# A change to a kernel

A Trainium2 kernel in raw Bass. Each change is traced through the code before it is run; then its result is given, and at the end why.

## The inputs

From the reference program:

~~~python
kernel_name = 'mk_gnn_resnorm_d1_gnn_r8_b0dc7f'
_drawn_inputs = setup_inputs
def setup_inputs(seed: int=0):
    np.random.seed(seed)
    _w = jnp.asarray
    def _rec_inputs():
        import jax
        import jax.numpy as jnp
        _gk = jax.random.key(seed)
        x = -0.000202 + 1 * jax.random.normal(jax.random.fold_in(_gk, 1), (12500, 64), jnp.float32)
        src = jax.random.randint(jax.random.fold_in(_gk, 2), (200000,), 0, 12500, jnp.int32)
        dst = jax.random.randint(jax.random.fold_in(_gk, 3), (200000,), 0, 12500, jnp.int32)
        _o = jnp.argsort(dst, stable=True)
        src = src[_o]
        dst = dst[_o]
        return (x, src, dst)
    x, src, dst = _rec_inputs()
    def _L0_gnn_setup():
        import jax, jax.numpy as jnp
        import numpy as np
        N_NODES = 12500
        N_EDGES = 150000
        HID = 64
        N_LAYERS = 3
        GAMMA = -0.45
        ZETA = 1.05
        key = jax.random.key(seed)
        ks = jax.random.split(key, 8)
        s = 0.05
        return {'features': jax.random.normal(ks[0], (N_NODES, HID), jnp.float32), 'nb_W': jax.random.normal(ks[1], (N_LAYERS, HID, HID), jnp.float32) * s, 'nb_b': jnp.zeros((N_LAYERS, HID), jnp.float32), 'self_W': jax.random.normal(ks[2], (N_LAYERS, HID, HID), jnp.float32) * s, 'self_b': jnp.zeros((N_LAYERS, HID), jnp.float32), 'att1_W': jax.random.normal(ks[3], (N_LAYERS, 2 * HID, HID), jnp.float32) * s, 'att1_b': jnp.zeros((N_LAYERS, HID), jnp.float32), 'att2_W': jax.random.normal(ks[4], (N_LAYERS, HID, 1), jnp.float32) * s, 'att2_b': jnp.zeros((N_LAYERS, 1), jnp.float32), 'row': jax.random.randint(ks[5], (N_EDGES,), 0, N_NODES, jnp.int32), 'col': jax.random.randint(ks[6], (N_EDGES,), 0, N_NODES, jnp.int32)}
    _L0_gnn_all = _L0_gnn_setup()
    _L0_gnn_in = {k: v for k, v in _L0_gnn_all.items() if k in ('nb_W', 'nb_b', 'self_W', 'self_b', 'att1_W', 'att1_b', 'att2_W', 'att2_b')}
    del _L0_gnn_all
    return {'x': x, 'src': src, 'dst': dst, 'L0_gnn_nb_W': _L0_gnn_in['nb_W'], 'L0_gnn_nb_b': _L0_gnn_in['nb_b'], 'L0_gnn_self_W': _L0_gnn_in['self_W'], 'L0_gnn_self_b': _L0_gnn_in['self_b'], 'L0_gnn_att1_W': _L0_gnn_in['att1_W'], 'L0_gnn_att1_b': _L0_gnn_in['att1_b'], 'L0_gnn_att2_W': _L0_gnn_in['att2_W'], 'L0_gnn_att2_b': _L0_gnn_in['att2_b']}
def setup_inputs(seed=0):
    import zlib
    import numpy as np
    out = dict(_drawn_inputs(seed))
    spreads = {'L0_gnn_nb_b': (0.0, 0.8),
     'L0_gnn_self_b': (0.0, 0.8),
     'L0_gnn_att1_b': (0.0, 0.8),
     'L0_gnn_att2_b': (0.0, 0.8)}
    factors = {'L0_gnn_nb_W': 8.0, 'L0_gnn_self_W': 8.0, 'L0_gnn_att1_W': 8.0, 'L0_gnn_att2_W': 8.0}
    for name, (base, spread) in spreads.items():
        noise = np.random.default_rng([zlib.crc32(name.encode()), seed]).standard_normal(out[name].shape)
        drawn = base * np.exp(spread * noise) if base else spread * noise
        out[name] = jnp.asarray(drawn.astype(out[name].dtype))
    for name, factor in factors.items():
        out[name] = (out[name] * factor).astype(out[name].dtype)
    return out
~~~

## The kernel

This version passes the check below. Parts that the changes do not touch are left out, as marked.

~~~python
import math
from contextlib import ExitStack
import concourse.bass as bass
from concourse import mybir
F32 = mybir.dt.float32
BF16 = mybir.dt.bfloat16
I32 = mybir.dt.int32
ALU = mybir.AluOpType
ACT = mybir.ActivationFunctionType
AX = mybir.AxisListType
ds = bass.ds
GAMMA, ZETA = -0.45, 1.05
PARTS = 128
# ... lines 14 to 16 left out
    def __init__(self, sem, base=0):
        self.sem, self.base, self.n = sem, base, 0
# ... lines 19 to 23 left out
def build(nc, x, src, dst, nb_W, nb_b, self_W, self_b, att1_W, att1_b, att2_W, att2_b, out):
    NODES, HID = x.shape
    EDGES = src.shape[0]
    LAYERS = nb_W.shape[0]
    U = 8
    GRP = 4
    BLOCKS = ceil_div(NODES, PARTS)
    NODE_STEPS = ceil_div(BLOCKS, 2 * GRP)
    NB = NODE_STEPS * 2 * GRP
# ... lines 33 to 40 left out
    QUADS = TILES // (4 * U)
# ... lines 42 to 47 left out
    BASE = 1 << 30
    COL_AT, BLOCK_AT = 8, 22
    HI_AT = COL_AT + LANE_BITS
    LAST_KEY = BASE | NONE << BLOCK_AT | PARTS
# ... lines 52 to 59 stand in the diff
    PICKS = SLOTS // 2
    CHUNK = PICKS // 3
    assert RUNS // (SLOTS + 1) <= GROUPS - QUADS and COLS == 2 * GROUP_EDGES and GROUPS % 2 == 0
    FAR = 200
    HIST_STEPS = ceil_div(BLOCKS, 2)
# ... lines 65 to 75 left out
    ctx = ExitStack()
    with ctx:
        def sb(name, shape, dt):
            return ctx.enter_context(nc.sbuf_tensor(name, shape, dt))
        def sem(name):
            return ctx.enter_context(nc.semaphore(name))
        def two(name):
            return [sem(f"{name}{h}") for h in range(2)]
        def four(name):
            return [sem(f"{name}{h}") for h in range(4)]
        qx_table = nc.dram_tensor("qx_table", (TABLE, 2 * HID), F32, kind="Internal").ap()
        y_table = nc.dram_tensor("y_table", (TABLE, HID), F32, kind="Internal").ap()
        kept_x = nc.dram_tensor("kept_x", (3 * QUADS * PARTS, U * HID), F32, kind="Internal").ap()
        col_rows = nc.dram_tensor("col_rows", (COLS, PARTS), BF16, kind="Internal").ap()
# ... lines 90 to 96 stand in the diff
        qx_rows = qx_table.rearrange("(p b) d -> p b d", p=PARTS)
        iota_i = sb("iota_i", [PARTS, PARTS], I32)
        iota_b = sb("iota_b", [PARTS, PARTS], BF16)
        iota_f = sb("iota_f", [PARTS, PARTS], F32)
        part_i = sb("part_i", [PARTS, 1], I32)
        part_f = sb("part_f", [PARTS, 1], F32)
        last_key = sb("last_key", [PARTS, 1], F32)
        ident_b = sb("ident_b", [PARTS, PARTS], BF16)
        ident_f = sb("ident_f", [PARTS, PARTS], F32)
        zeros_b = sb("zeros_b", [PARTS, 512], BF16)
        odd = sb("odd", [PARTS, 4], F32)
        odd_i = sb("odd_i", [PARTS, 1], I32)
        eps = sb("eps", [PARTS, 1], F32)
        one = sb("one", [PARTS, 1], F32)
# ... lines 111 to 117 stand in the diff
        d3 = sb("d3", [PARTS, 3, NB], BF16)
        rows_sum = sb("rows_sum", [PARTS, NB], F32)
        stat = sb("stat", [PARTS, 4, NB], F32)
# ... lines 121 to 145 left out
        picked_rows = [words[:, 3 * COLS // 2:3 * COLS // 2 + CHUNK * PARTS],
                       words[:, 3 * COLS // 2 + CHUNK * PARTS:3 * COLS // 2 + 2 * CHUNK * PARTS],
                       acc_flat[:, 3 * (TILES + AHEAD):3 * (TILES + AHEAD) + CHUNK * PARTS].bitcast(I32)]
        part_at = sb("part_at", [PARTS, 2], I32)
# ... lines 150 to 159 stand in the diff
        w_cur = sb("w_cur", [PARTS, 2, PARTS], F32)
        bias_cur = sb("bias_cur", [PARTS, 2], F32)
        a1_cur = sb("a1_cur", [PARTS, 2, PARTS], F32)
        b1_cur = sb("b1_cur", [PARTS, HID], F32)
# ... lines 164 to 169 left out
        onehot_t = ring("onehot_t", [PARTS, U, PARTS], F32)
# ... lines 171 to 174 left out
        hidden = ring("hidden", [PARTS, U, HID], F32)
# ... lines 176 to 186 left out
        spare = onehots[:, :, :].rearrange("p k m -> p (k m)").bitcast(F32)
        k_hot = [sb("k_hot0", [PARTS, U, PARTS], F32), in_p3([U, PARTS], F32),
                 spare[:, 0:U * PARTS].rearrange("p (k m) -> p k m", m=PARTS)]
        g_x = spare[:, U * PARTS:U * PARTS + U * HID].rearrange("p (k d) -> p k d", d=HID)
        got = ring("got", [PARTS, U, 2 * HID], F32) + [g_hot, k_hot[0]]
        picked = in_p3([U, NB], F32)
        k_x = [sb("k_x0", [PARTS, U, HID], F32), sb("k_x1", [PARTS, U, HID], F32), in_p3([U, HID], F32)]
        look_new = [k_x[c][:, :, :].rearrange("p k d -> p (k d)").bitcast(BF16) for c in range(2)]
# ... lines 195 to 219 stand in the diff
        s_iota, s_const, s_open = sem("s_iota"), sem("s_const"), sem("s_open")
        s_chain, s_hits, s_hitsum = sem("s_chain"), two("s_hits"), two("s_hitsum")
        s_hist, s_tiles, s_need = sem("s_hist"), sem("s_tiles"), sem("s_need")
# ... lines 223 to 229 stand in the diff
        a_got, a_add, a_kept, a_idx = ([sem(f"{name}{c}") for c in range(3)] for name in ("a_got", "a_add", "a_kept", "a_idx"))
        s_ranked, s_kk, s_place, s_scat, s_perm = sem("s_ranked"), sem("s_kk"), sem("s_place"), sem("s_scat"), sem("s_perm")
        s_nodes, s_nodest, s_slots, s_slotst, s_pickin, s_unpacked = (
            sem("s_nodes"), sem("s_nodest"), sem("s_slots"), sem("s_slotst"), sem("s_pickin"), sem("s_unpacked"))
        s_picked, s_lanes, s_lanest = [sem(f"s_picked{c}") for c in range(3)], sem("s_lanes"), sem("s_lanest")
        w_in, x_in, x_made, x_used = sem("w_in"), [sem(f"x_in{c}") for c in range(3)], sem("x_made"), two("x_used")
        a_hot, a_tr, a_trc, a_p, a_sum, a_sig, a_m3, a_row = (
            sem("a_hot"), sem("a_tr"), sem("a_trc"), sem("a_p"),
            sem("a_sum"), sem("a_sig"), sem("a_m3"), sem("a_row"))
        a_ch = sem("a_ch")
        m_rows, m_ch, m_sqrt, m_d, m_y, m_yst = (
            sem("m_rows"), sem("m_ch"), sem("m_sqrt"), sem("m_d"), sem("m_y"), sem("m_yst"))
        g_idx, g_got, g_w, g_o, g_acc = two("g_idx"), two("g_got"), sem("g_w"), sem("g_o"), sem("g_acc")
        a_colin, a_look, a_lookst, k_lookin, k_xin, k_o = (
            [sem(f"{name}{c}") for c in range(3)] for name in ("a_colin", "a_look", "a_lookst", "k_lookin", "k_xin", "k_o"))
        t_zero, a_hotst = sem("t_zero"), [sem(f"a_hotst{c}") for c in range(3)]
        k_hotin, k_cast = ([sem(f"{name}{c}") for c in range(3)] for name in ("k_hotin", "k_cast"))
# ... lines 247 to 257 left out
        def of_step(s):
            return slice(s * 2 * GRP, (s + 1) * 2 * GRP) if isinstance(s, int) else ds(s * 2 * GRP, 2 * GRP)
        def stores(l, s):
            b, j = s
            return l * (NODE_STEPS // 4 + (j < NODE_STEPS % 4)) + b
        def node_done(l, k, s):
            return l * (2 * NODE_STEPS) + (s + (k * NODE_STEPS + 1))
# ... lines 265 to 282 left out
        block = ctx.enter_context(nc.Block())
        @block.sync
        def _(sp):
            def load(to, of):
                loads[0] += 16
                sp.dma_start(to, of).then_inc(s_load, 16)
            sp.wait_ge(s_open, 1)
            for to, of, signal in ((row_in, src, s_rows), (col_in, dst, s_load)):
                sp.dma_start(to[:, 0:EC], of[0:EC * PARTS].rearrange("(p c) -> p c", c=EC)).then_inc(signal, 16)
                if EREST:
                    sp.dma_start(to[0:EREST, EC:EC + 1],
                                 of[EC * PARTS:EDGES].rearrange("(p c) -> p c", c=1)).then_inc(signal, 16)
            loads[0] += ROW_LOADS
# ... lines 296 to 305 stand in the diff
                        load(bias_all[half, l, 0:1], self_b[l].rearrange("(p c) -> p c", c=1))
                        load(bias_all[half, l, 1:2], nb_b[l].rearrange("(p c) -> p c", c=1))
            load(b1_all[:, :, :], att1_b.partition_broadcast(PARTS))
            load(a2_all[:, :, :], att2_W.rearrange("l k o -> l (k o)").partition_broadcast(PARTS))
# ... lines 310 to 313 left out
            sp.dma_start(node_rows.rearrange("(p t) e -> p (t e)", p=PARTS), sorted_of.bitcast(I32)).then_inc(s_nodest, 16)
            sp.wait_ge(s_lo, 1)
# ... lines 316 to 322 stand in the diff
                             pick_rows_of[:, 1, h * PICKS:(h + 1) * PICKS]).then_inc(s_pickin, 16)
            for i in range(2):
                for half in (slice(0, 512), slice(512, U * PARTS)):
# ... lines 326 to 335 left out
            sp.wait_ge(t_table, 16)
            sp.wait_ge(t_zero, 96)
# ... lines 338 to 343 stand in the diff
                    sp.wait_ge(n_xs, l * NODE_STEPS + (s + 1))
                    sp.sem_inc(sp_go, 1)
                    sp.dma_start(qx_rows[:, of_step(s), :], got[j][:, :, :]).then_inc(n_qst[j], 16)
# ... lines 347 to 351 left out
                def load_columns(b, i):
                    c = i % 3
                    if not isinstance(b, int):
                        sp.wait_ge(a_lookst[c], (l * QUADS + (b + (i // 3))) * 16)
                        sp.sem_inc(sp_go, 1)
# ... lines 357 to 453 left out
        def _(pool):
# ... lines 455 to 466 left out
            for i in range(PICKS):
                pool.indirect_dma_start(
                    picked_rows[i // CHUNK][:, i % CHUNK * PARTS:(i % CHUNK + 1) * PARTS], None, node_rows,
                    bass.IndirectOffsetOnAxis(ap=pick_row[:, i:i + 1], axis=0)
# ... lines 471 to 484 stand in the diff
                    for j in range(4):
                        take_x(b * 4 + j, b, j)
                for s in range(NODE_STEPS // 4 * 4, NODE_STEPS):
                    take_x(s, s // 4, s % 4)
                for j in range(4):
                    pool.wait_ge(n_qst[j], stores(l + 1, (0, j)) * 16)
                pool.sem_inc(pool_go, 1)
                with pool.Fori(0, QUADS) as b:
                    for j in range(3):
                        pool.wait_ge(a_idx[j], l * (QUADS + 1) + (b + 1))
                        pool.sem_inc(pool_go, 1)
# ... lines 496 to 517 left out
        def _(pe):
            mm = nc.tensor.matmul
            turn = nc.tensor.transpose
            def plus(to, lhsT, rhs):
                return mm(to, lhsT, rhs, start=False, stop=True, skip_group_check=True)
            pe.wait_ge(s_const, 1)
            mm(bank[5][:, :], zeros_b[:, 0:PARTS], zeros_b[:, :], start=True, stop=True, skip_group_check=True)
            with pe.Fori(0, HIST_STEPS) as b:
                for h in range(2):
                    pe.wait_ge(s_hits[h], b + 1)
                    for at in range(0, ECOLS, 512):
                        w = min(512, ECOLS - at)
                        last = plus(bank[5][:, 0:w], band[:, ds(b * 2 + (PARTS - 2 * HIST_STEPS + h), PARTS)],
                                    hits[h][:, at:at + w])
# ... lines 532 to 538 stand in the diff
                if n == TURNS - 1:
                    pe.wait_ge(s_ranked, 1)
                    for h in range(2):
                        last = turn(bank[7][:, h * PARTS:(h + 1) * PARTS], other[:, h * PARTS:(h + 1) * PARTS], ident_f[:, :])
                    last.then_inc(s_kk, 1)
                    of = other
                    pe.wait_ge(s_perm, 16)
                    pe.wait_ge(s_lo, 1)
                for c in range(COLS // PARTS):
                    last = turn(bank[c // 4][:, (c % 4) * PARTS:(c % 4 + 1) * PARTS],
                                of[:, c * PARTS:(c + 1) * PARTS], ident_f[:, :])
                    if c % 4 == 3:
# ... lines 551 to 557 stand in the diff
                    pe.wait_ge(n_x, l * NODE_STEPS + (s + 1))
                    if not isinstance(s, int) or s >= 2:
                        pe.wait_ge(n_xtc, l * NODE_STEPS + (s - 1))
                    for i in range(GRP):
                        last = turn(bank[h][:, i * PARTS:(i + 1) * PARTS],
                                    x_cur[:, s * (2 * GRP) + 2 * i:s * (2 * GRP) + 2 * i + 2, :].rearrange("p b d -> p (b d)"), ident_f[:, :])
                    last.then_inc(n_xt, 1)
                def first_product(k, s, h):
                    pe.wait_ge(n_xtc, l * NODE_STEPS + (s + 1))
                    if k or not isinstance(s, int) or s >= 2:
                        pe.wait_ge(n_fc, node_done(l, k, s) - 2)
                    mm(bank[2 + h][:, :], w_cur[:, k, :], p_all[:, of_step(s), :].rearrange("p b d -> p (b d)"),
                       start=True, stop=True).then_inc(n_f, 1)
                def second_product(k, s, h):
                    pe.wait_ge(n_fc, node_done(l, k, s))
                    if k or not isinstance(s, int) or s >= 2:
                        pe.wait_ge(n_q, node_done(l, k, s) - 2)
                    for i in range(GRP):
                        last = mm(bank[4 + h][:, i * PARTS:(i + 1) * PARTS], f_t[h][:, i * PARTS:(i + 1) * PARTS],
                                  a1_cur[:, k, :], start=True, stop=True)
                    last.then_inc(n_pq, 1)
                def node_step(k, s, h, ahead):
                    if ahead > 1 and k == 0:
                        turn_nodes(s + 2, h)
                    if ahead > 0:
                        first_product(k, s + 1, 1 - h)
# ... lines 584 to 589 stand in the diff
                    node_step(0, s, s % 2, NODE_STEPS - 1 - s)
                first_product(1, 0, NODE_STEPS % 2)
                with pe.Fori(0, NODE_STEPS // 2) as b:
# ... lines 593 to 598 left out
                def turn_hot(j, g):
                    pe.wait_ge(a_hot, l * (GROUPS + 2) + (g + 1))
                    pe.wait_ge(a_trc, l * (GROUPS + 2) + g)
                    for k in range(U):
                        last = turn(bank_t[:, k, :], hot[j][:, k, :], ident_b[:, :])
                    last.then_inc(a_tr, 1)
                def clear(to):
                    return mm(to[:, :], zeros_b[:, 0:PARTS], zeros_b[:, :], start=True, stop=True, skip_group_check=True)
                def row_terms(h, g, *read):
# ... lines 608 to 611 left out
                        pe.wait_ge(*read)
                    for k in range(U):
                        p_block = p_all[:, ds(ids[k], 1), :].rearrange("p o d -> p (o d)")
# ... lines 615 to 639 stand in the diff
                turn_hot(1, 1)
                with pe.Fori(0, QUADS) as b:
                    for j in range(4):
# ... lines 643 to 646 left out
                        else:
                            row_terms(1 - j % 2, g + 1, a_sum, l * GROUPS + g)
# ... lines 649 to 655 stand in the diff
                        pe.wait_ge(a_m3, l * GROUPS + (g + 1))
                        for k in range(U):
                            last = plus(bank_r[:, ds(at[k] * 4, 3)], hot[j][:, k, :], mask3[j % 2][:, k, :])
                        last.then_inc(a_row, 1)
                plus(bank_r[:, 0:4], zeros_b[:, 0:PARTS], zeros_b[:, 0:4]).then_inc(m_rows, 1)
                def pick_rows(b, i):
                    k = b * 3 + i
                    pe.wait_ge(k_lookin[i % 3], ringed(l, b, i) * 16)
                    for q in range(2):
# ... lines 665 to 667 left out
                        for e in range(U // 2):
                            for s in range(3):
                                last = mm(bank_d[n % 3][:, e, 0:NB], look_t[i % 3][:, q * (U // 2) + e, :],
                                          d3[:, s, :], start=(s == 0), stop=(s == 2))
                        last.then_inc(k_rows, 1)
                def load_spots(g):
                    pe.load(spot, spot_of[0:1, ds(g * U, U)])
                def sum_edges(to, hot, rows, there, ready, half, after):
                    clear(to)
                    pe.wait_ge(*there)
                    for k in range(U):
                        at = pe.snap(spot[k], min_val=0, max_val=U - 1)
                        if k % (U // 2) == 0:
                            pe.wait_ge(ready, half + (k // (U // 2) + 1))
                        last = plus(to[:, ds(at * HID, HID)], hot[:, k, :], rows[:, k, 0:HID])
# ... lines 683 to 689 left out
                with pe.Fori(0, QUADS) as b:
                    m = l * QUADS + b
                    for i in range(3):
# ... lines 693 to 698 left out
                        if i == 1:
                            pe.wait_ge(g_acc, m)
                            sum_edges(bank[3], g_hot, g_x, (g_w, m + 1), g_xs, m * 2, b * 4 + 2).then_inc(g_o, 1)
                pe.sem_inc(pe_go, 1)
        @block.scalar
        def _(act):
            a = nc.scalar
            for n in range(TURNS):
                for q in (0, 2):
                    act.wait_ge(s_turn, 4 * n + q + 1)
                    a.copy(turned_to(n, q), turned_out(n, q)).then_inc(s_even, 1)
            act.wait_ge(s_edges, 1)
            with act.Fori(0, LAYERS) as l:
                def keep_nodes(s, h):
                    act.wait_ge(n_xt, l * NODE_STEPS + (s + 1))
                    a.copy(p_all[:, of_step(s), :].rearrange("p b d -> p (b d)"), bank[h][:, :]).then_inc(n_xtc, 1)
                def hide(k, s, h):
                    act.wait_ge(n_f, node_done(l, k, s))
# ... lines 717 to 726 stand in the diff
                    if k:
                        for j in range(3):
# ... lines 729 to 741 stand in the diff
                    a.copy(onehot_t[h][:, :, :], bank_t).then_inc(a_trc, 1)
                def make_look(b, j):
                    act.wait_ge(a_colin[j], ringed(l, b, j) * 16)
# ... lines 745 to 750 stand in the diff
                    for j in range(4):
                        g = b * 4 + j
# ... lines 753 to 757 left out
                        if j > 0:
                            to = j - 1
                            act.wait_ge(a_add[to], l * QUADS + (b + 1))
                            act.wait_ge(a_kept[to], (l * QUADS + (b + 1)) * 16)
                            a.copy(index[to][:, :], col_id[:, ds((g + 3) * U, U)]).then_inc(a_idx[to], 1)
                act.wait_ge(m_ch, l * 7 + 2)
                a.activation(stat[:, 0, :], rows_sum[:, :], ACT.Sqrt).then_inc(m_sqrt, 1)
                for j in range(2):
                    act.wait_ge(a_idx[j], (l + 1) * (QUADS + 1))
                    a.copy(index[j][:, :], col_id[:, (4 * j + 3) * U:(4 * j + 4) * U]).then_inc(g_idx[j], 1)
                def scale_rows(to, rows, by, signal):
                    for k in range(U):
                        last = a.activation(to[:, k, 0:HID], rows[:, k, 0:HID], ACT.Copy, scale=by(k))
# ... lines 771 to 782 left out
                with act.Fori(0, B_BODIES) as b:
                    for i in range(6):
# ... lines 785 to 794 left out
                        a.copy(index[j][:, :], col_id[:, ds((b * 8 + (4 * j + 11)) * U, U)]).then_inc(g_idx[j], 1)
                        cast_hot(b * 2, i + 1)
            for c in range(PIECES):
                some = piece(c)
                act.wait_ge(f_mid, c + 1)
                a.activation(acc[:, some, :], total[:, some, :], ACT.Square).then_inc(f_sq, 1)
                act.wait_ge(f_var, c + 1)
                a.activation(stat[:, 2, some], stat[:, 1, some], ACT.Sqrt, bias=eps[:, :],
                             scale=1.0 / HID).then_inc(f_sqrt, 1)
        @block.vector
        def _(dve):
# ... lines 806 to 808 left out
            def link(instruction, steps=None):
                (steps or c).mark(instruction)
                (steps or c).wait(dve)
# ... lines 812 to 819 stand in the diff
            v.memset(band[:, 0:PARTS - 1], 0.0)
            v.memset(band[:, PARTS - 1:PARTS], 1.0)
# ... lines 822 to 851 left out
            with dve.Fori(0, HIST_STEPS) as b:
                for h in range(2):
                    dve.wait_ge(s_hitsum[h], b)
                    v.tensor_scalar(hits[h], bucket, down[:, ds(b * 2 + (PARTS - 2 * HIST_STEPS + h), 1)], None,
                                    ALU.is_equal).then_inc(s_hits[h], 1)
# ... lines 857 to 866 left out
            link(v.tensor_reduce(cnt[:, 0:1], bank[5][:, :], AX.X, ALU.add))
            link(v.tensor_scalar(cnt_i[:, 0:1], cnt[:, 0:1], float(PARTS - 1), None, ALU.add))
            link(v.tensor_scalar(cnt_i[:, 1:2], cnt_i[:, 0:1], shift, None, ALU.logical_shift_right))
# ... lines 870 to 876 stand in the diff
            def build_onehot(to, of):
                wide = [PARTS, U, PARTS]
                return v.tensor_tensor(to[:, :, :], iota_b[:, :].unsqueeze(1).to_broadcast(wide),
# ... lines 880 to 883 left out
            def stage(n, bit):
                of, to = (keys[(n + h) % 2].rearrange("p (n two m) -> p n two m", two=2, m=1 << bit) for h in range(2))
# ... lines 886 to 889 left out
            def take_turned(n):
                for q in (1, 3):
                    dve.wait_ge(s_turn, 4 * n + q + 1)
                    last = v.tensor_copy(turned_to(n, q), turned_out(n, q)).then_inc(s_odd, 1)
# ... lines 894 to 897 left out
            for k in range(1, COL_BITS + 1):
# ... lines 899 to 903 left out
                elif k < COL_BITS:
                    half = keys[n % 2].rearrange("p (h m) -> p h m", h=2)
# ... lines 906 to 963 left out
            link(v.tensor_tensor(pair[0], run_by, run_start, ALU.mult))
            for r in range(ROUNDS):
                eight = picks[:, 0, r * U:(r + 1) * U]
# ... lines 967 to 973 stand in the diff
            link(v.tensor_scalar(at, number, LANE_BITS, None, ALU.logical_shift_right))
            link(v.tensor_scalar(at, at, -1.0, float(GROUP_EDGES), ALU.mult, ALU.add))
# ... lines 976 to 989 stand in the diff
            dve.wait_ge(s_nodest, 16)
            v.tensor_scalar(lane_row, lane_keys, 2 * PARTS - 1, None, ALU.bitwise_and)
# ... lines 992 to 995 left out
            v.tensor_scalar(pick_row, pick_in, 8, None, ALU.logical_shift_right).then_inc(s_unpacked, 1)
# ... lines 997 to 1010 left out
            for part in range(3):
                dve.wait_ge(s_picked[part], 16 * CHUNK)
                v.tensor_tensor(lanes_out[part].rearrange("p (i e) -> p i e", e=PARTS),
                                picked_rows[part].rearrange("p (i e) -> p i e", e=PARTS),
                                pick_base[:, part * CHUNK:(part + 1) * CHUNK].unsqueeze(2).to_broadcast(picked_wide),
                                ALU.subtract).then_inc(s_lanes, 1)
            dve.wait_ge(t_table, 16)
            dve.wait_ge(s_lanes, 3)
            dve.sem_inc(s_edges, 1)
            dve.wait_ge(s_edges, 1)
            k_blk, g_blk = dve.alloc_register("k_blk"), dve.alloc_register("g_blk")
            with dve.Fori(0, LAYERS) as l:
                for cur, every in ((b1_cur, b1_all), (a2_cur, a2_all)):
                    v.tensor_copy(cur[:, :], every[:, ds(l, 1), :].rearrange("p o d -> p (o d)"))
                v.tensor_copy(b2_cur[:, :], b2_all[:, ds(l, 1)]).then_inc(l_end, 1)
# ... lines 1026 to 1033 stand in the diff
                                    b1_cur[:, :].unsqueeze(1).to_broadcast([PARTS, 2 * GRP, HID]), ALU.add).then_inc(n_q, 1)
                    v.tensor_tensor(total[:, of_step(s), :], total[:, of_step(s), :], x_cur[:, of_step(s), :], ALU.add)
                with dve.Fori(0, NODE_STEPS // 4) as b:
# ... lines 1037 to 1041 left out
                dve.wait_ge(n_x, (l + 1) * NODE_STEPS)
                dve.sem_inc(dve_go, 1)
# ... lines 1044 to 1048 left out
                def build_hot(j, g, summed_up, stored):
                    dve.wait_ge(a_row, l * (GROUPS + 1) + summed_up)
                    if j < 3:
                        dve.wait_ge(a_hotst[j], (l * QUADS + stored) * 16)
                    build_onehot(hot[j], row_lo[:, ds(g * U, U)]).then_inc(a_hot, 1)
                def build_slots(b, r):
# ... lines 1055 to 1063 stand in the diff
                for g in range(2):
                    build_hot(g, g, 0, 0)
                with dve.Fori(0, QUADS) as b:
                    for j in range(4):
                        h = j % 2
                        g = b * 4 + j
                        at = g * U
# ... lines 1071 to 1077 left out
                        terms = bank_p[h]
                        if j < 3:
                            dve.wait_ge(a_got[j], (l * QUADS + (b + 1)) * GOT)
# ... lines 1081 to 1087 stand in the diff
                        link(v.tensor_reduce(sm[:, 0, :], hidden[h][:, :, :], AX.X, ALU.add), e)
                        if j < 3:
                            build_slots(b, 3 * j + 2)
# ... lines 1091 to 1101 left out
                        v.tensor_tensor(m3[:, :, 2], sm[:, 4, :], m3[:, :, 1], ALU.subtract).then_inc(a_m3, 1)
# ... lines 1103 to 1115 left out
                def look_up(i, k, at):
                    for q in range(2):
# ... lines 1118 to 1120 left out
                        for e in range(q * (U // 2), (q + 1) * (U // 2)):
                            last = v.scalar_tensor_tensor(
# ... lines 1123 to 1150 left out
                with dve.Fori(0, B_BODIES) as b:
                    for i in range(6):
                        k = b * 6 + i
                        at, next_at = look_step(b, i) * U, look_step(b, i + 1) * U
# ... lines 1155 to 1211 left out
~~~

## The check

Each version is built for the chip and then run in the instruction-level simulator with its race detector on. The run must end, and the outputs must be finite and agree with the reference within bounds. A version can fail by a data race, a semaphore race, a deadlock, NaN or inf, wrong values, a read of memory that it has not written, or a refusal by the build. The simulator fills memory that was never written with NaN and refuses most reads of bytes that still belong to an earlier tile. The race detector takes semaphore waits and drains, with what follows from them, as order. Queue order serves between TensorE's matmuls and transposes, except in the row-tile case below; on another engine it does not order a compute instruction's write after an earlier compute instruction's read, whatever the distance. It also counts as data races, when nothing orders them, two engines on one PSUM bank and 32-partition quadrant, reads included; two matmuls from different row tiles of one tiling mode into one bank and quadrant; and two Pool instructions in which different Q7 cores both read or both write the same 16 partitions, the cores being counted from each operand's start partition. A wait on an engine's compute instruction covers its earlier compute instructions. Most reads of SBUF or PSUM bytes last written under another tensor's name are refused, padding included.

## Change 1, to the kernel above

~~~diff
--- before.py
+++ after.py
@@ -52,8 +52,9 @@
     assert ECOLS + BLOCKS <= COLS and TILES + AHEAD <= COLS and NODES < 1 << BLOCK_AT - COL_AT and BLOCKS < NONE
     ROUNDS = 9
     SLOTS = ROUNDS * U
-    SLOT_BITS, PER_WORD = 10, 3
-    WORDS = SLOTS // PER_WORD
+    PARTS_OF = 3
+    Q_BYTES = PARTS_OF * HID * 2
+    OUT_COLS = 256
     RUNS = TILES + BLOCKS * (BLOCKS - 1)
     ALL_GROUPS = 2 * PARTS
     GROUP_EDGES = U * PARTS
@@ -90,7 +91,7 @@
         sorted_keys = nc.dram_tensor("sorted_keys", (ALL_GROUPS, GROUP_EDGES), F32, kind="Internal").ap()
         node_rows = nc.dram_tensor("node_rows", (COLS, PARTS), I32, kind="Internal").ap()
         pick_rows_of = nc.dram_tensor("pick_rows_of", (PARTS // 2, 2, SLOTS), I32, kind="Internal").ap()
-        slot_words = nc.dram_tensor("slot_words", (PARTS // 2, 2, WORDS), I32, kind="Internal").ap()
+        slot_words = nc.dram_tensor("slot_words", (PARTS // 2, 2, 2 * SLOTS), I32, kind="Internal").ap()
         slot_lanes = nc.dram_tensor("slot_lanes", (PARTS // 2 * SLOTS, PARTS), BF16, kind="Internal").ap()
         row_hot = nc.dram_tensor("row_hot", ((3 * QUADS + 1) * PARTS, U * PARTS), BF16, kind="Internal").ap()
         look_hot = nc.dram_tensor("look_hot", ((K_STEPS + 2) * PARTS, U * PARTS), BF16, kind="Internal").ap()
@@ -111,7 +112,10 @@
         minus_part = sb("minus_part", [PARTS, 1], F32)
         x_cur = sb("x_cur", [PARTS, NB, HID], F32)
         total = sb("total", [PARTS, NB, HID], F32)
-        acc = sb("acc", [PARTS, NB + U, HID], F32)
+        acc_q3 = sb("acc_q3", [PARTS, NB * PARTS_OF * HID // 2], F32)
+        acc = acc_q3[:, 0:(NB + U) * HID].rearrange("p (b d) -> p b d", d=HID)
+        q3 = acc_q3[:, :].bitcast(BF16).rearrange("p (b s d) -> p b s d", s=PARTS_OF, d=HID)
+        q3_bytes = acc_q3[:, :].bitcast(mybir.dt.uint8)
         p_all = sb("p_all", [PARTS, NB, HID], F32)
         p3 = p_all[:, :, :].rearrange("p b d -> p (b d)").bitcast(BF16)
         d_node = sb("d_node", [PARTS, NB], F32)
@@ -150,10 +154,7 @@
         group_i = sb("group_i", [PARTS, 2], I32)
         ranks = sb("ranks", [PARTS, 9, 2], F32)
         ranks_i = sb("ranks_i", [PARTS, 3, 2], I32)
-        q_res = acc[:, 0:NB, :]
-        w_all = sb("w_all", [PARTS, LAYERS, 2, PARTS], F32)
         bias_all = sb("bias_all", [PARTS, LAYERS, 2], F32)
-        a1_all = sb("a1_all", [PARTS, LAYERS, 2, PARTS], F32)
         b1_all = sb("b1_all", [PARTS, LAYERS, HID], F32)
         a2_all = sb("a2_all", [PARTS, LAYERS, HID], F32)
         b2_all = sb("b2_all", [PARTS, LAYERS], F32)
@@ -195,25 +196,32 @@
         look_new.append(sb("look_new2", [PARTS, U * PARTS], BF16)[:, :])
         hot_in = [look_new[2]] + [sb(f"hot_in{c}", [PARTS, U * PARTS], BF16)[:, :] for c in (1, 2)]
         slot_in = [hot_in[1], hot_in[2], sb("slot_in2", [PARTS, U * PARTS], BF16)[:, :]]
-        slot_hot = [k_hot[0], sb("slot_hot1", [PARTS, U, PARTS], F32)]
-        slot_word = sb("slot_word", [1, WORDS], I32)
+        slot_hot = [k_hot[0][:, :, :].rearrange("p k m -> p (k m)").bitcast(BF16)[:, h * U * PARTS:(h + 1) * U * PARTS]
+                    for h in range(2)]
+        slot_word = sb("slot_word", [1, 2 * SLOTS], I32)
+        q_rest = [onehot_t[j // 2][:, :, :].rearrange("p k m -> p (k m)")[:, j % 2 * 512:(j % 2 + 1) * 512]
+                  .rearrange("p (b d) -> p b d", d=HID) for j in range(4)]
         iota_e, run_by = (onehot_t[h][:, :, :].rearrange("p k m -> p (k m)") for h in range(2))
         iota_e = iota_e.bitcast(I32)
         picks = spare[:, 0:8 * SLOTS].rearrange("p (k s) -> p k s", s=SLOTS)
         picks_i = picks.bitcast(I32)
-        packed = spare[:, 8 * SLOTS:8 * SLOTS + WORDS].bitcast(I32)
-        pick_in, pick_row, pick_base = (spare[:, 9 * SLOTS + k * PICKS:9 * SLOTS + (k + 1) * PICKS].bitcast(I32)
+        slot_at = spare[:, 8 * SLOTS:10 * SLOTS].bitcast(I32)
+        pick_in, pick_row, pick_base = (spare[:, 10 * SLOTS + k * PICKS:10 * SLOTS + (k + 1) * PICKS].bitcast(I32)
                                         for k in range(3))
         lanes_out = [t.bitcast(BF16)[:, 0:CHUNK * PARTS] for t in (iota_e, run_by)]
         lanes_out.append(onehots[:, 2 * U:4 * U, :].rearrange("p k m -> p (k m)")[:, 0:CHUNK * PARTS])
         f_t = [hidden[h][:, :, :].rearrange("p k d -> p (k d)") for h in range(2)]
         cnt = sb("cnt", [PARTS, 4], F32)
         cnt_i = sb("cnt_i", [PARTS, 2], I32)
-        cnt_w = sb("cnt_w", [PARTS, PARTS], F32)
-        bank = [ctx.enter_context(nc.psum_tensor(f"bank{i}", [PARTS, 512], F32)) for i in range(8)]
+        cnt_w = hidden[0][:, 0:2, :].rearrange("p k d -> p (k d)")
+        bank = [ctx.enter_context(nc.psum_tensor(f"bank{i}", [PARTS, 512], F32)) for i in range(4)]
+        bank_q = ctx.enter_context(nc.psum_tensor("bank_q", [PARTS, 4 * 512], F32))
+        bank += [bank_q[:, i * 512:(i + 1) * 512] for i in range(4)]
+        q_bytes = bank_q[:, :].bitcast(mybir.dt.uint8)
+        q_parts = bank_q[:, :].rearrange("p (k c) -> p k c", c=OUT_COLS)
         bank_t = bank[0][:, :].bitcast(BF16).rearrange("p (k m) -> p k m", k=U)
         bank_p = [bank[2 + h][:, :].rearrange("p (k d) -> p k d", k=U) for h in range(2)]
-        bank_r = bank[6]
+        bank_r = bank[1]
         bank_d = [bank[4 + c][:, :].rearrange("p (k m) -> p k m", k=U // 2) for c in range(3)]
         s_rows, s_load = sem("s_rows"), sem("s_load")
         pool_go, pe_go, dve_go, sp_go = sem("pool_go"), sem("pe_go"), sem("dve_go"), sem("sp_go")
@@ -223,7 +231,8 @@
         s_stage, s_turn, s_even, s_odd, s_lo, s_edges = (
             sem("s_stage"), sem("s_turn"), sem("s_even"), sem("s_odd"), sem("s_lo"), sem("s_edges"))
         t_table = sem("t_table")
-        n_cur = sem("n_cur")
+        n_cur, n_w, q_hi, q_left, q_mid, q_lo, a_parts = (
+            sem("n_cur"), sem("n_w"), sem("q_hi"), sem("q_left"), sem("q_mid"), four("q_lo"), sem("a_parts"))
         n_x, n_xt, n_xtc, n_f, n_fc, n_pq, n_q, n_xs = (
             sem("n_x"), sem("n_xt"), sem("n_xtc"), sem("n_f"), sem("n_fc"), sem("n_pq"), sem("n_q"), sem("n_xs"))
         n_qst = four("n_qst")
@@ -296,10 +305,6 @@
             load(total[:, 0:FULL, :], x[0:FULL * PARTS, :].rearrange("(b p) d -> p b d", p=PARTS))
             if LAST:
                 load(total[0:LAST, FULL, :], x[FULL * PARTS:NODES, :])
-            for half in (slice(0, HID), slice(HID, 2 * HID)):
-                for k, w, a1 in ((0, self_W, att1_W[:, HID:2 * HID, :]), (1, nb_W, att1_W[:, 0:HID, :])):
-                    load(w_all[half, :, k, half], w.rearrange("l k m -> k l m"))
-                    load(a1_all[half, :, k, half], a1.rearrange("l k m -> k l m"))
             with nc.allow_non_contiguous_dma(reason="a few hundred biases"):
                 for l in range(LAYERS):
                     for half in (slice(0, HID), slice(HID, 2 * HID)):
@@ -316,7 +321,7 @@
             sp.dma_start(col_rows.rearrange("(p t) e -> p (t e)", p=PARTS), col_lo).then_inc(t_table, 16)
             sp.wait_ge(s_slots, 1)
             sp.dma_start(pick_rows_of.rearrange("q h s -> (q h) s"), picks_i[:, 6, :]).then_inc(s_slotst, 16)
-            sp.dma_start(slot_words.rearrange("q h s -> (q h) s"), packed).then_inc(s_slotst, 16)
+            sp.dma_start(slot_words.rearrange("q h s -> (q h) s"), slot_at).then_inc(s_slotst, 16)
             sp.wait_ge(s_slotst, 32)
             for h in range(2):
                 sp.dma_start(pick_in[h * (PARTS // 2):(h + 1) * (PARTS // 2), :],
@@ -338,6 +343,10 @@
             sp.wait_ge(s_lanest, 96)
             sp.sem_inc(sp_go, 1)
             with sp.Fori(0, LAYERS) as l:
+                for half in (slice(0, HID), slice(HID, 2 * HID)):
+                    for k, w, a1 in ((0, self_W, att1_W[:, HID:2 * HID, :]), (1, nb_W, att1_W[:, 0:HID, :])):
+                        for to, of in ((w_cur, w), (a1_cur, a1)):
+                            sp.dma_start(to[half, k, half], of[ds(l, 1), :, :].rearrange("o k m -> (o k) m")).then_inc(n_w, 16)
                 def store_step(s, b, j):
                     sp.wait_ge(n_q, node_done(l, 0, s))
                     sp.sem_inc(sp_go, 1)
@@ -471,14 +480,15 @@
                 ).then_inc(s_picked[i // CHUNK], 16)
             pool.wait_ge(s_edges, 1)
             with pool.Fori(0, LAYERS) as l:
-                for cur, every in ((w_cur, w_all), (a1_cur, a1_all)):
-                    pool.tensor_copy(cur[:, :, :], every[:, ds(l, 1), :, :].rearrange("p o k d -> p (o k) d"))
                 pool.tensor_copy(bias_cur[:, :], bias_all[:, ds(l, 1), :].rearrange("p o k -> p (o k)")).then_inc(n_cur, 1)
                 def take_x(s, b, j):
                     pool.wait_ge(n_x, l * NODE_STEPS + (s + 1))
                     pool.wait_ge(n_qst[j], stores(l, (b, j)) * 16)
                     pool.sem_inc(pool_go, 1)
                     pool.tensor_copy(got[j][:, :, HID:2 * HID], x_cur[:, of_step(s), :]).then_inc(n_xs, 1)
+                    pool.wait_ge(q_mid, l * NODE_STEPS + (s + 1))
+                    pool.sem_inc(pool_go, 1)
+                    pool.tensor_tensor(q3[:, of_step(s), 2, :], q_rest[j], q3[:, of_step(s), 1, :], ALU.subtract).then_inc(q_lo[j], 1)
                 pool.wait_ge(k_cast[0], l * (QUADS + 1))
                 pool.sem_inc(pool_go, 1)
                 with pool.Fori(0, NODE_STEPS // 4) as b:
@@ -532,7 +542,7 @@
                     last.then_inc(s_hitsum[h], 1)
             plus(bank[5][:, 0:8], zeros_b[:, 0:PARTS], zeros_b[:, 0:8]).then_inc(s_hist, 1)
             pe.wait_ge(s_tiles, 1)
-            mm(bank[7][:, 0:PARTS], cnt_w[:, :], ident_f[:, :], start=True, stop=True).then_inc(s_need, 1)
+            mm(bank[7][:, 0:PARTS], cnt_w, ident_f[:, :], start=True, stop=True).then_inc(s_need, 1)
             for n in range(TURNS):
                 pe.wait_ge(s_stage, marks_before(n))
                 of = keys[stages_before(n) % 2]
@@ -551,7 +561,7 @@
                         last.then_inc(s_turn, 1)
             blk = [[pe.alloc_register(f"pe_blk{h}_{k}") for k in range(U)] for h in range(2)]
             spot = [pe.alloc_register(f"pe_spot{k}") for k in range(U)]
-            word = [pe.alloc_register(f"pe_word{k}") for k in range(U)]
+            q_at, k_at = ([pe.alloc_register(f"pe_{name}{k}") for k in range(U)] for name in ("q_at", "k_at"))
             pe.wait_ge(s_edges, 1)
             with pe.Fori(0, LAYERS) as l:
                 def turn_nodes(s, h):
@@ -584,6 +594,7 @@
                     second_product(k, s, h)
                 turn_nodes(0, 0)
                 turn_nodes(1, 1)
+                pe.wait_ge(n_w, (l + 1) * (16 * 8))
                 pe.wait_ge(n_cur, l + 1)
                 first_product(0, 0, 0)
                 for s in range(NODE_STEPS):
@@ -615,25 +626,24 @@
                         if read:
                             last = mm(bank_p[h][:, k, :], onehot_t[h][:, k, :], p_block, start=True, stop=True)
                         else:
-                            last = plus(bank[7][:, k * HID:(k + 1) * HID], onehot_t[h][:, k, :], p_block)
+                            last = plus(q_parts[:, k, 0:HID], onehot_t[h][:, k, :], p_block)
                     last.then_inc(a_p, 1)
                 def column_terms(b, j):
                     n = l * QUADS + b
                     if j == 0:
-                        pe.wait_ge(n_q, node_done(l, 0, NODE_STEPS - 1))
+                        for i in range(4):
+                            pe.wait_ge(q_lo[i], stores(l + 1, (0, i)))
                         pe.wait_ge(w_in, (n + 1) * 16)
                         pe.sem_inc(pe_go, 1)
-                    pe.load(word, slot_word[0:1, j * U:(j + 1) * U])
                     for r in range(3 * j, 3 * j + 3):
+                        pe.load(q_at + k_at, slot_word[0:1, 2 * U * r:2 * U * (r + 1)])
                         pe.wait_ge(x_made, n * ROUNDS + (r + 1))
                         for i in range(U):
-                            at, part = divmod((r - 3 * j) * U + i, PER_WORD)
-                            bits = pe.snap(word[at], min_val=0, max_val=BASE - 1) >> SLOT_BITS * part
-                            k = bits & U - 1
-                            s = nc.s_assert_within((bits >> 3) & PARTS - 1, 0, NB - 1,
-                                                   skip_runtime_bounds_check_because="a column's block is below BLOCKS")
-                            last = plus(bank[7][:, ds(k * HID, HID)], slot_hot[r % 2][:, i, :],
-                                        q_res[:, ds(s, 1), :].rearrange("p o d -> p (o d)"))
+                            of = pe.snap(q_at[i], min_val=0, max_val=(NB - 1) * Q_BYTES)
+                            to = pe.snap(k_at[i], min_val=0, max_val=(U - 1) * OUT_COLS * 4)
+                            last = plus(q_bytes[:, ds(to, PARTS_OF * HID * 4)].bitcast(F32),
+                                        slot_hot[r % 2][:, i * PARTS:(i + 1) * PARTS],
+                                        q3_bytes[:, ds(of, Q_BYTES)].bitcast(BF16))
                         last.then_inc(x_used[r % 2], 1)
                 turn_hot(0, 0)
                 row_terms(0, 0, a_sum, l * GROUPS)
@@ -649,7 +659,8 @@
                         turn_hot((j + 2) % 4, g + 2)
                         if j == 0:
                             pe.wait_ge(a_sum, l * GROUPS + g)
-                            clear(bank[7])
+                            for i in range(4):
+                                clear(bank[4 + i])
                         if j < 2:
                             column_terms(b, j)
                         at = [pe.snap(r, min_val=0, max_val=BLOCKS - 1) for r in blk[j % 2]]
@@ -717,10 +728,15 @@
                     if k or not isinstance(s, int) or s >= 2:
                         act.wait_ge(n_pq, node_done(l, k, s) - 2)
                     a.activation(f_t[h], bank[2 + h][:, :], ACT.Relu, bias=bias_cur[:, k:k + 1]).then_inc(n_fc, 1)
-                def node_step(k, s, h, ahead):
+                def split_middle(s, j):
+                    act.wait_ge(q_left, l * NODE_STEPS + (s + 1))
+                    a.copy(q3[:, of_step(s), 1, :], q_rest[j]).then_inc(q_mid, 1)
+                def node_step(k, s, h, ahead, j=None):
                     hide(k, s, h)
                     if ahead > 1 and k == 0:
                         keep_nodes(s + 2, h)
+                    if k == 0 and j is not None:
+                        split_middle(s - 1, (j - 1) % 4)
                 keep_nodes(0, 0)
                 keep_nodes(1, 1)
                 for k in range(2):
@@ -729,13 +745,18 @@
                             if j < 2:
                                 act.wait_ge(g_idx[j], l * (B_BODIES + 1))
                             a.copy(index[j][:, :], col_id[:, j * U:(j + 1) * U]).then_inc(a_idx[j], 1)
-                    for s in range(2):
-                        node_step(k, s, (k * NODE_STEPS + s) % 2, 2)
-                    with act.Fori(1, NODE_STEPS // 2 - 1) as b:
+                    if k == 0:
+                        for s in range(NODE_STEPS):
+                            node_step(k, s, s % 2, NODE_STEPS - 1 - s, s % 4 if s else None)
+                        split_middle(NODE_STEPS - 1, (NODE_STEPS - 1) % 4)
+                    else:
                         for s in range(2):
-                            node_step(k, b * 2 + s, (k * NODE_STEPS + s) % 2, 2)
-                    for s in range(NODE_STEPS // 2 * 2 - 2, NODE_STEPS):
-                        node_step(k, s, (k * NODE_STEPS + s) % 2, NODE_STEPS - 1 - s)
+                            node_step(k, s, (k * NODE_STEPS + s) % 2, 2)
+                        with act.Fori(1, NODE_STEPS // 2 - 1) as b:
+                            for s in range(2):
+                                node_step(k, b * 2 + s, (k * NODE_STEPS + s) % 2, 2)
+                        for s in range(NODE_STEPS // 2 * 2 - 2, NODE_STEPS):
+                            node_step(k, s, (k * NODE_STEPS + s) % 2, NODE_STEPS - 1 - s)
                 def keep_turned(h, g, picked_up):
                     act.wait_ge(a_tr, l * (GROUPS + 2) + (g + 1))
                     act.wait_ge(a_p, l * (GROUPS + 1) + picked_up)
@@ -745,6 +766,8 @@
                     a.activation(look_new[j], look_new[j], ACT.Abs, bias=minus_part[:, :]).then_inc(a_away, 1)
                     act.wait_ge(a_away, l * K_STEPS + b * 3 + (j + 1))
                     a.activation(look_new[j], look_new[j], ACT.Relu, bias=one[:, :], scale=-1.0).then_inc(a_look[j], 1)
+                for j in range(4):
+                    act.wait_ge(q_lo[j], stores(l + 1, (0, j)))
                 keep_turned(0, 0, 0)
                 keep_turned(1, 1, 0)
                 with act.Fori(0, QUADS) as b:
@@ -812,8 +835,8 @@
             v.memset(row_in[:, EC:ECOLS], NONE * PARTS)
             v.memset(col_in[:, EC:ECOLS], 0)
             v.memset(total[:, FULL:NB, :], 0.0)
-            v.memset(w_all[:, :, :, :], 0.0)
-            v.memset(a1_all[:, :, :, :], 0.0).then_inc(s_open, 1)
+            v.memset(w_cur[:, :, :], 0.0)
+            v.memset(a1_cur[:, :, :], 0.0).then_inc(s_open, 1)
             v.memset(zeros_b[:, :], 0.0)
             v.memset(eps[:, :], 1e-5)
             v.memset(one[:, :], 1.0)
@@ -870,7 +893,7 @@
             link(v.tensor_scalar(cnt[:, 1:2], cnt_i[:, 1:2], 1.0, None, ALU.max))
             link(v.tensor_scalar(cnt[:, 2:3], cnt[:, 1:2], float(PARTS), None, ALU.mult))
             link(v.tensor_tensor(cnt[:, 3:4], cnt[:, 2:3], cnt[:, 0:1], ALU.subtract))
-            v.tensor_copy(cnt_w[:, :], cnt[:, 3:4].to_broadcast([PARTS, PARTS])).then_inc(s_tiles, 1)
+            v.tensor_copy(cnt_w, cnt[:, 3:4].to_broadcast([PARTS, PARTS])).then_inc(s_tiles, 1)
             dve.wait_ge(s_need, 1)
             link(v.tensor_scalar(unused, bank[7][:, 0:BLOCKS], part_f[:, :], last_key[:, :], ALU.is_le, ALU.mult))
             link(v.tensor_tensor(keys[0][:, ECOLS:ECOLS + BLOCKS], pad_keys, unused, ALU.max))
@@ -967,7 +990,7 @@
                 link(v.max(eight, pair[r % 2]))
                 link(v.match_replace(pair[(r + 1) % 2], eight, pair[r % 2], 0.0))
             value, null = picks[:, 0, :], picks[:, 2, :]
-            number, hi, at, far, which, short = (picks_i[:, k, :] for k in (1, 3, 4, 5, 6, 7))
+            number, hi, at, far, which = (picks_i[:, k, :] for k in (1, 3, 4, 5, 6))
             v.tensor_scalar(null, value, 0.0, float(FAR), ALU.is_equal, ALU.mult)
             link(v.tensor_copy(number, value))
             v.tensor_scalar(hi, number, PARTS - 1, None, ALU.bitwise_and)
@@ -976,14 +999,11 @@
             link(v.tensor_scalar(at, at, LANE_BITS, None, ALU.logical_shift_right))
             link(v.tensor_scalar(at, at, float(U - 1), None, ALU.min))
             link(v.tensor_tensor(far, hi, null, ALU.add))
-            v.scalar_tensor_tensor(out=short, in0=hi, scalar=3, in1=at, op0=ALU.logical_shift_left, op1=ALU.bitwise_or)
+            rounds = slot_at.rearrange("p (r c k) -> p r c k", c=2, k=U)
+            v.tensor_scalar(rounds[:, :, 0, :], hi.rearrange("p (r k) -> p r k", k=U), float(Q_BYTES), None, ALU.mult)
+            v.tensor_scalar(rounds[:, :, 1, :], at.rearrange("p (r k) -> p r k", k=U), float(OUT_COLS * 4), None, ALU.mult)
             link(v.scalar_tensor_tensor(out=which, in0=at, scalar=8, in1=far, op0=ALU.logical_shift_left, op1=ALU.bitwise_or))
-            link(v.tensor_tensor(which, which, part_at[:, 1:2].to_broadcast([PARTS, SLOTS]), ALU.bitwise_or))
-            three = short.rearrange("p (w c) -> p w c", c=PER_WORD)
-            link(v.scalar_tensor_tensor(out=packed, in0=three[:, :, 1], scalar=SLOT_BITS, in1=three[:, :, 0],
-                                        op0=ALU.logical_shift_left, op1=ALU.bitwise_or))
-            v.scalar_tensor_tensor(out=packed, in0=three[:, :, 2], scalar=2 * SLOT_BITS, in1=packed,
-                                   op0=ALU.logical_shift_left, op1=ALU.bitwise_or).then_inc(s_slots, 1)
+            v.tensor_tensor(which, which, part_at[:, 1:2].to_broadcast([PARTS, SLOTS]), ALU.bitwise_or).then_inc(s_slots, 1)
             take_turned(TURNS - 1)
             USED = TILES + AHEAD
             lane_keys = lanes[:, 0:USED]
@@ -1026,8 +1046,12 @@
                 def give_columns(s, b, j):
                     dve.wait_ge(n_pq, node_done(l, 0, s))
                     dve.wait_ge(n_qst[j], stores(l, (b, j)) * 16)
-                    v.tensor_copy(q_res[:, of_step(s), :], bank[4 + j % 2][:, :].rearrange("p (b d) -> p b d", d=HID))
-                    v.tensor_copy(got[j][:, :, 0:HID], bank[4 + j % 2][:, :].rearrange("p (b d) -> p b d", d=HID)).then_inc(n_q, 1)
+                    q_out = bank[4 + j % 2][:, :].rearrange("p (b d) -> p b d", d=HID)
+                    v.tensor_copy(q3[:, of_step(s), 0, :], q_out).then_inc(q_hi, 1)
+                    dve.wait_ge(q_lo[j], stores(l, (b, j)))
+                    dve.wait_ge(q_hi, l * NODE_STEPS + (s + 1))
+                    v.tensor_tensor(q_rest[j], q_out, q3[:, of_step(s), 0, :], ALU.subtract).then_inc(q_left, 1)
+                    v.tensor_copy(got[j][:, :, 0:HID], q_out).then_inc(n_q, 1)
                 def keep_rows(s, h):
                     dve.wait_ge(n_pq, node_done(l, 1, s))
                     v.tensor_tensor(p_all[:, of_step(s), :], bank[4 + h][:, :].rearrange("p (b d) -> p b d", d=HID),
@@ -1055,9 +1079,7 @@
                     h = r % 2
                     dve.wait_ge(x_in[r % 3], (l * (3 * QUADS) + (b * 3 + (r // 3 + 1))) * 16)
                     dve.wait_ge(x_used[h], l * (slots_used(h) * QUADS) + (b * slots_used(h) + r // 2))
-                    v.tensor_scalar(slot_hot[h].rearrange("p k m -> p (k m)") if h == 0 else
-                                    slot_hot[h][:, :, :].rearrange("p k m -> p (k m)"),
-                                    slot_in[r % 3], part_f[:, :], None, ALU.is_equal).then_inc(x_made, 1)
+                    v.tensor_scalar(slot_hot[h], slot_in[r % 3], part_f[:, :], None, ALU.is_equal).then_inc(x_made, 1)
                 dve.wait_ge(s_lanest, 96)
                 dve.wait_ge(n_qst[3], stores(l + 1, (0, 3)) * 16)
                 dve.sem_inc(dve_go, 1)
@@ -1081,7 +1103,10 @@
                             v.tensor_tensor(terms, terms, got[j][:, :, 0:HID], ALU.add).then_inc(a_add[j], 1)
                             dve.wait_ge(a_add[j], l * QUADS + (b + 1))
                         else:
-                            terms = bank[7][:, :].rearrange("p (k d) -> p k d", k=U)
+                            terms = hidden[h][:, :, :]
+                            v.tensor_reduce(terms, q_parts[:, :, 0:PARTS_OF * HID].rearrange("p k (s d) -> p k d s", s=PARTS_OF),
+                                            AX.X, ALU.add).then_inc(a_parts, 1)
+                            dve.wait_ge(a_parts, l * QUADS + (b + 1))
                         link(v.scalar_tensor_tensor(out=hidden[h][:, :, :], in0=terms, scalar=0.0,
                                                     in1=a2_cur[:, :].unsqueeze(1).to_broadcast([PARTS, U, HID]),
                                                     op0=ALU.max, op1=ALU.mult), e)
~~~

### Trace

1. The diff, in order.
- `PARTS_OF`, `Q_BYTES` = 384 and `OUT_COLS` = 256 replace the packed words. `slot_words` rows grow to 144.
- `acc_q3` gives `acc`, `q3` and `q3_bytes`.
- `w_all`, `a1_all` and `q_res` go.
- `slot_hot` becomes two bf16 halves of `k_hot[0]`. `q_rest` lies in `onehot_t`, `slot_at` in `spare`, `cnt_w` in `hidden[0]`.
- `bank[4..7]` become one PSUM tensor, and `bank_r` moves from bank 6 to bank 1.
- New semaphores: `n_w`, `q_hi`, `q_left`, `q_mid`, `q_lo[4]`, `a_parts`.
- SP loads weights per layer. Pool makes part 2. PE waits `n_w` and `q_lo`, loads 16 registers per round and writes 192 columns at byte offsets.
- ACT makes part 1 and unrolls k=0.
- DVE makes part 0 and the rest, writes `slot_at`, and reduces three parts.

2. Sizes. BLOCKS = 98, NODE_STEPS = 13, NB = 104, SLOTS = 72. `acc_q3` is 104*3*64/2 = 9984 fp32 = 39936 B, and `acc` needs 112*64 = 7168 of them. SBUF adds 11264 + 480 B and frees 3072 + 3072 + 4096 + 512 = 10752 B. Growth is 992 B, so no sum is needed. PSUM is 4 single banks plus 4, eight in all.

3. Weights. Is `w_cur` written before its zeroing? The memsets end in `s_open`, which SP waits first. DMAs per layer are 2 halves * 2 k * 2 tensors = 8, so +128, and PE waits `(l + 1) * (16 * 8)`: 128, 256, 384. The off-diagonal halves stay zero. Overwriting for layer l+1 needs SP to be behind the k=1 products of layer l. SP feeds the later column and look-up loads, whose waits lie partly in left-out lines. That link is likely but not printed.

4. Does `q_rest` overwrite `lanes_out` while it is being stored? `q_rest[0]` is in `onehot_t[0]`, as is `lanes_out[0]`, and DVE waits `s_lanest` only after `give_columns`. But SP does `wait_ge(s_lanest, 96)` before issuing the `n_w` loads, PE waits `n_w` before its first product, and DVE waits `n_pq`. This chain closes it.

5. Splitting, step 0. DVE waits `n_pq`, writes part 0 (`q_hi` = 1), waits `q_lo[0]` >= 0 and `q_hi` >= 1, and writes the rest (`q_left` = 1). ACT copies part 1 (`q_mid` = 1). Pool subtracts it from the rest (`q_lo[0]` = 1). Step 4 reuses `q_rest[0]` and waits `q_lo[0]` >= 1. Step 12 has b=3, j=0 and waits 3. The layer totals are 4, 3, 3, 3, equal to `stores(1, (0, j))`, which PE and ACT wait for. ACT handles step s-1 after `hide(s)`, and step 12 after the loop, so all 13 are made.

6. Is there a cycle? DVE at step 4 needs Pool's step 0, which needs ACT's split of step 0, placed after `hide(1)`. That needs only `first_product(1)`. ACT's split at s=12 handles 11, whose rest needs `q_lo[3]` from step 7. Nothing waits forward. `n_q` stands on the last of the three DVE reads of the bank, so PE's reuse two steps later is ordered.

7. Do the wider q3 rows overrun live `acc` rows from the previous layer? Step s of q3 covers bytes 3072s to 3072(s+1); a step of `acc` is 2048 B. `n_pq` of step s follows `turn_nodes(s + 2)`, which waits `n_x >= l*13 + s + 3`, covering x steps 0 to s+2. For s=3, q3 ends at 12288, so `acc` step 5 is the last touched and is covered. For s=4 it ends at 15360 and touches `acc` step 7, while the `n_x` wait of that `turn_nodes` covers only steps 0 to 6. If the layer's last reads of `acc` are the per-step DVE instructions that increment `n_x`, they come before DVE's part-0 copy of step 0, whose `q_hi` DVE has waited for, so the part-0 write of step 4 is ordered behind them. The check does not accept queue order there, but it accepts that wait. Those readers are in left-out lines 1155 to 1211. Whether they are the last reads stays open.

8. PE column terms. Register `q_at` is hi*384, at most 97*384 = 37248, below the bound 39552. `k_at` is at most 7*1024 = 7168, and 7168 + 768 = 7936 <= 8192. Each k has 1024 B, two to a 2 KiB bank, so no output crosses a bank. A null pick has number 0: hi = 0, then 1024 >> 7 = 8, limited to 7; its lane one-hot is empty. The layout `(r c k)` matches loading `2*U*r` onward as q then k. Both operands are bf16, and three bf16 parts keep nearly the whole fp32 value.

9. `slot_word` reload. The loads now run through r = 8, where the last used to precede r = 6. SP's wait before reloading is left out. A signal from the end of the quad covers both forms; one from r = 6 would not.

10. Banks 4 to 7. All four are cleared at j == 0 after `a_sum` reaches `l*GROUPS + g`, which covers DVE's group g-1. Row terms hit columns 0:64 of each k. The reduce reads 0:192 of each 256 as `k d s`, all cleared or written. Its destination `hidden[1]` was last read by a linked reduce at j=1. `a_parts` goes 1, 2, ... and matches its wait, so the in-place product that follows is ordered.

11. `bank_r` in bank 1. Transposes use bank 1 in k=0 only, and each ACT read is awaited through `n_xtc`. In A, `bank_t` is bank 0 and `bank_p` banks 2 and 3. Its initial clear and the next user in B are left out. B's look-ups need `d3`, made from the row sums, which orders B behind the read if they come first.

12. `slot_hot` halves share `k_hot[0]` with what appears to be `got[3]`; DVE waits `n_qst[3]` before building slots, and A gathers only j < 3. `slot_at` takes spare columns 576 to 720 of... corrected: 8*72 = 576 up to 10*72 = 720, and the pick fields run 720 to 828, so they are disjoint. `s_slots` on the last DVE instruction covers the earlier ones. `cnt_w` is 128 columns and PE waits `s_tiles`.

13. Legality. Pool touches SBUF only, as the Trainium skill's PSUM page demands. DVE's subtraction has one PSUM input. The PSUM writes of the column terms are fp32 matmul outputs. The byte views with register offsets start at multiples of 384 and 1024, so they are element-aligned.

14. Weighing. No printed line shows a certain fault. The riskiest new access is the q3 write over later `acc` rows (step 7), whose last readers are not printed; next is the `slot_word` reload. The counts, bounds and bank waits that are printed all agree, so the forecast is a pass, with a data race as the main alternative.

Verdict before the run: it passes the check (chance of passing: 66 in 100).

### Result

The version passed the check.

## Why change 1 passed

A near version failed with a data race:

~~~text
RaceCondition: Single-core race (core 0)
WRITE(onehot_t0) without proper synchronization with prior op READ(onehot_t0) which is Pool instruction #74, but this WRITE is only synchronized with Pool instructions through #71.
Prior Instruction I-1120 :  PL TensorTensor out=[dt.bfloat16@acc_q3_set+18560:[[19968, 128], [192, 8], [1, 64]]] in=[dt.float32@onehot_t0_set:[[1024, 128], [1, 512]], dt.bfloat16@acc_q3_set+18496:[[19968, 128], [192, 8], [1, 64]]] op=AluOpType.subtract  update:S[q_lo0]++1
[cut]
~~~

From that version to this one:

~~~diff
--- before.py
+++ after.py
@@ -767,4 +767,6 @@
                     act.wait_ge(a_away, l * K_STEPS + b * 3 + (j + 1))
                     a.activation(look_new[j], look_new[j], ACT.Relu, bias=one[:, :], scale=-1.0).then_inc(a_look[j], 1)
+                for j in range(4):
+                    act.wait_ge(q_lo[j], stores(l + 1, (0, j)))
                 keep_turned(0, 0, 0)
                 keep_turned(1, 1, 0)
~~~

The place that the near version breaks is the reuse of `onehot_t` as `q_rest`. Pool reads `q_rest[j]` to make `q3[:, of_step(s), 2, :]`. ACT then overwrites the same bytes with `a.copy(onehot_t[h][:, :, :], bank_t)` in `keep_turned`. Its wait on `a_tr` leads to PE's turning of `hot`, its wait on `a_p` is for 0 in layer 0, and PE waits for `q_lo` only later, in `column_terms`. ACT's own `q_mid` comes before Pool's read, so it does not cover that read either.

This version adds `act.wait_ge(q_lo[j], stores(l + 1, (0, j)))` for all four j before `keep_turned(0, 0, 0)`. In layer 0 the values are 4, 3, 3, 3, which are all 13 subtractions.

The near version lacks that loop. Its message names Pool's subtract with output offset 18560 = 12 * 1536 + 128, which is step 12, part 2. It reads the first 512 columns of `onehot_t0`, which is `q_rest[0]`, and increments `q_lo0`. The writer is not named, but the only lines added are waits on ACT just before `keep_turned(0, 0, 0)`, which writes `onehot_t[0]`, and with them the run passes. The rule comes from the message: a write must be synchronized with an earlier read on another engine.

On a chip. No chip run of this version is shown, and a pass in the simulator leaves that open.

The trace in hindsight. The forecast was right, but no step tested the hazard that the near version shows. Step 5 notes that PE and ACT wait for the `q_lo` totals; it never asks what ACT overwrites next. Step 4 examines `q_rest` only against `lanes_out`, and step 14 ranks other risks first.
Step 6 is false in "That needs only `first_product(1)`": ACT's split of step 0 also stands behind `keep_nodes(3, 1)`, so it needs PE's `turn_nodes(3, 1)` and `n_x`. That chain has no cycle either.
Step 2 is false in "so no sum is needed": growth of 992 B fits only if that much was free, which no printed line shows; the build accepted it.
The sums recount: 992 B of growth, 128 per layer on `n_w`, 39552 as the bound.
Steps 3, 7, 9 and 11 rest on left-out lines. The pass settles their doubts for the simulator only.

To carry over. When a scratch buffer is laid over one that a later phase overwrites, take the last read by each engine and find the wait that orders the first later writer behind it, also where that writer's other waits come from a different engine.
